# A change to a kernel

A Trainium2 kernel in raw Bass. Each change is traced through the code before it is run; then its result is given, and at the end why.

## The inputs

From the reference program:

~~~python
kernel_name = 'mk_conv_preact_d2_conv_nchw32_r2_99e93e'
_drawn_inputs = setup_inputs
def setup_inputs(seed: int=0):
    np.random.seed(seed)
    _w = jnp.asarray
    def _rec_inputs():
        import jax
        import jax.numpy as jnp
        _gk = jax.random.key(seed)
        x = -0.000125 + 0.9999 * jax.random.normal(jax.random.fold_in(_gk, 1), (16, 32, 128, 128), jnp.float32)
        return x
    x = _rec_inputs()
    def _L0_conv_setup():
        import jax, jax.numpy as jnp
        import numpy as np
        STRIDE = 1
        PADDING = 1
        key = jax.random.key(seed)
        k1, k2 = jax.random.split(key)
        x = jax.random.normal(k1, (16, 32, 128, 128), dtype=jnp.float32)
        weight = jax.random.normal(k2, (32, 32, 3, 3), dtype=jnp.float32) * 0.05
        threshold = jnp.array([0.04], dtype=jnp.float32)
        return {'x': x, 'weight': weight, 'threshold': threshold}
    _L0_conv_all = _L0_conv_setup()
    _L0_conv_in = {k: v for k, v in _L0_conv_all.items() if k in ('weight', 'threshold')}
    del _L0_conv_all
    def _L1_conv_setup():
        import jax, jax.numpy as jnp
        import numpy as np
        BS, CIN, COUT, H, W, K = (16, 32, 32, 112, 112, 5)
        key = jax.random.key(seed)
        k1, k2 = jax.random.split(key)
        img = jax.random.normal(k1, (BS, CIN, H, W), dtype=jnp.float32)
        kernel = jax.random.uniform(k2, (COUT, CIN, K, K), dtype=jnp.float32, minval=-0.1, maxval=0.1)
        bias = jnp.zeros((COUT,), dtype=jnp.float32)
        return {'img': img, 'kernel': kernel, 'bias': bias}
    _L1_conv_all = _L1_conv_setup()
    _L1_conv_in = {k: v for k, v in _L1_conv_all.items() if k in ('kernel', 'bias')}
    del _L1_conv_all
    return {'x': x, 'L0_conv_weight': _L0_conv_in['weight'], 'L0_conv_threshold': _L0_conv_in['threshold'], 'L1_conv_kernel': _L1_conv_in['kernel'], 'L1_conv_bias': _L1_conv_in['bias']}
def setup_inputs(seed=0):
    import zlib
    import numpy as np
    out = dict(_drawn_inputs(seed))
    spreads = {'L1_conv_bias': (0.0, 0.1)}
    factors = {}
    for name, (base, spread) in spreads.items():
        noise = np.random.default_rng([zlib.crc32(name.encode()), seed]).standard_normal(out[name].shape)
        drawn = base * np.exp(spread * noise) if base else spread * noise
        out[name] = jnp.asarray(drawn.astype(out[name].dtype))
    for name, factor in factors.items():
        out[name] = (out[name] * factor).astype(out[name].dtype)
    return out
~~~

## The kernel

This version passes the check below. Lines that stand in the diff are not repeated here, as marked.

~~~python
from contextlib import ExitStack
import concourse.bass as bass
import concourse.mybir as mybir
F32 = mybir.dt.float32
F16 = mybir.dt.float16
U32 = mybir.dt.uint32
ALU = mybir.AluOpType
ACT = mybir.ActivationFunctionType
AX = mybir.AxisListType
C = 32
Q = 4
P = Q * C
K3, K5 = 3, 5
GROUP = 2
EPS = 1e-5
SLOTS = 8
BANKS = 4
B_MEAN, B_VAR, B_SETUP = 4, 5, 6
PIX = 2.0 ** 7
LOW = 2.0 ** 11
WTOP = 2.0 ** 14
class Image:
    def __init__(self, k, c):
        self.k, self.c = k, c
    def __add__(self, d):
        return Image(self.k, self.c + d)
    def number(self):
        return self.c if isinstance(self.k, int) and self.k == 0 else 2 * self.k + self.c
    def buffer(self):
# ... lines 30 to 41 stand in the diff
        def sem(name):
            return ctx.enter_context(nc.semaphore(name))
        x_odd = sbuf("x_odd", [P, NJ + 1, W])
        x_even = sbuf("x_even", [P, 2, NJ, W])
        mid = sbuf("mid", [P, 2, NJ, W])
        conv_out = sbuf("conv_out", [P, BANKS, JS, W])
        a_hi = sbuf("a_hi", [P, NJ + 1, PITCH], F16)
        a_lo = sbuf("a_lo", [P, NJ + 1, PITCH], F16)
        b_hi = sbuf("b_hi", [P, NJ, PITCH], F16)
# ... lines 51 to 56 stand in the diff
        bn = sbuf("bn", [P, 2, SLOTS, 6])
        mv = sbuf("mv", [P, 2, 2])
        gmean = sbuf("gmean", [P, 2])
        spread = sbuf("spread", [P, 2])
        gvar = sbuf("gvar", [P, 2])
        root = sbuf("root", [P, 2])
        rinv = sbuf("rinv", [P, 2])
        newton = sbuf("newton", [P, 2])
        gscale = sbuf("gscale", [P, 2])
        zrow = sbuf("zrow", [C, W])
        carrier = sbuf("carrier", [P, 2])
        w3 = sbuf("w3", [P, C, T3])
        w5 = sbuf("w5", [P, C, T5])
        w3n = sbuf("w3n", [P, C, T3])
        parts3 = [sbuf(f"w3_{n}", [P, C, T3], F16) for n in ("hi", "his", "lo")]
        parts5 = [sbuf(f"w5_{n}", [P, C, T5], F16) for n in ("hi", "his", "lo")]
        thr = sbuf("thr", [P, 1])
        bias = sbuf("bias", [P, 1])
        ones = sbuf("ones", [P, P])
        score = sbuf("score", [P, T3])
        mask = sbuf("mask", [P, T3])
        mask0 = sbuf("mask0", [P, T3])
        small = sbuf("small", [P, 8])
        bound = sbuf("bound", [P, 2])
        power = sbuf("power", [P, 2])
        wfac = sbuf("wfac", [P, 2])
# ... lines 83 to 89 stand in the diff
        wchain = sem("wchain")
        ones_set = sem("ones_set")
        zeroed = sem("zeroed")
        w_summed = sem("w_summed")
        w3_split = sem("w3_split")
        w5_split = sem("w5_split")
        s3_set = sem("s3_set")
        placed = sem("placed")
        odd_in = sem("odd_in")
        even_in = [sem("even_in0"), sem("even_in1")]
        stored = [sem("stored0"), sem("stored1")]
        c1_done = sem("c1_done")
        c1_read = sem("c1_read")
        c2_done = sem("c2_done")
        c2_read = sem("c2_read")
        out_added = sem("out_added")
        bn_x = sem("bn_x")
        bn_mid = sem("bn_mid")
        stat_ready = sem("stat_ready")
        mean_mixed = sem("mean_mixed")
        spread_ready = sem("spread_ready")
        var_mixed = sem("var_mixed")
        var_ready = sem("var_ready")
        root_ready = sem("root_ready")
        gstep = sem("gstep")
# ... lines 115 to 133 stand in the diff
            turn(Image(0, -1), first=True)
            turn(Image(0, 0))
            turn(Image(0, 1), inner=True)
            turn(Image(0, 2), inner=True)
            with eng.Fori(0, (N - 4) // 2) as k:
                turn(Image(k, 3), inner=True)
                turn(Image(k, 4), inner=True)
            turn(Image(0, N - 1), last=True)
            turn(Image(0, N), end=True)
        def rows(image, r):
            return image.rearrange("c (j q) w -> q c j w", q=Q)[r]
# ... lines 145 to 157 stand in the diff
                                      rows(x[im.number()], q)).then_inc(even_in[im.buffer()], 16)
            def load_odd(im):
                for q in range(Q):
# ... lines 161 to 174 stand in the diff
                        load_even(i + 2)
                if inner or last or end:
                    o = i + -1
                    for s in range(0, SLOTS, 2):
                        sp.wait_ge(out_added, SLOTS * o.number() + s + 2)
                        for q in range(Q):
                            nc.sync.dma_start(
                                rows(out[o.number()], q)[:, s * JS:(s + 2) * JS, :],
                                mid[q * C:(q + 1) * C, o.buffer(), s * JS:(s + 2) * JS, :],
                            ).then_inc(stored[o.buffer()], 16)
            turn(Image(0, -1), first=True)
            turn(Image(0, 0))
            turn(Image(0, 1), inner=True)
            turn(Image(0, 2), inner=True)
            with sp.Fori(0, (N - 6) // 2) as k:
                turn(Image(k, 3), inner=True)
                turn(Image(k, 4), inner=True)
            turn(Image(0, N - 3), inner=True)
            turn(Image(0, N - 2), inner=True)
            turn(Image(0, N - 1), last=True)
            turn(Image(0, N), end=True)
            for b in range(2):
                sp.wait_ge(stored[b], 16 * Q * (SLOTS // 2) * (N // 2))
        @block.gpsimd
        def _(pool):
            nc.gpsimd.memset(zrow[:, :], 0.0)
# ... lines 201 to 214 stand in the diff
            copies = [0]
            def place(dst, src):
                nc.gpsimd.tensor_copy(dst, src).then_inc(placed, 1)
                copies[0] += 1
# ... lines 219 to 240 stand in the diff
                    m = mid[:, o.buffer(), s * JS:(s + 1) * JS, :]
                    nc.gpsimd.tensor_tensor(m, m, conv_out[:, s % BANKS, :, :], ALU.add).then_inc(out_added, 1)
            with pool.Fori(0, N // 2) as k:
                turn(Image(k, 0))
                turn(Image(k, 1))
        @block.scalar
        def _(act):
            def high(which, j, i):
                if which == 1:
                    n = i + 1
                    act.wait_ge(norm1, ITEMS1 * n.number() + j + 1)
                    if j < 4:
                        src = x_odd[:, j * RUN1:(j + 1) * RUN1, :]
                        dst = a_hi[:, j * RUN1:(j + 1) * RUN1, 2:2 + W]
                    else:
# ... lines 256 to 270 stand in the diff
                        nc.scalar.activation(conv_out[:, s % BANKS, :, :],
                                             psum[:, s % BANKS, :].rearrange("p (j w) -> p j w", j=JS),
                                             ACT.Identity, bias=bias[:, 0:1], scale=unscale[:, 1:2]).then_inc(c2_read, 1)
                    if end:
                        continue
                    if s == 2:
                        act.wait_ge(var_ready, i.number() + 2)
                        c0, c1 = (0, 1) if first else (1, 2) if last else (0, 2)
# ... lines 279 to 340 stand in the diff
                        v = x_odd[:, j * RUN1:(j + 1) * RUN1, :]
                        m, s = gmean[:, 0:1], gscale[:, 0:1]
                    else:
                        v = x_odd[0:C, NJ, :]
                        m, s = gmean[0:C, 0:1], gscale[0:C, 0:1]
# ... lines 346 to 352 stand in the diff
                if which == 1:
                    n = i + 1
                    count = ITEMS1 * n.number() + j + 1
                    dve.wait_ge(hi1, count)
                    if j < 4:
                        part, b0, b1 = slice(0, P), j * RUN1, (j + 1) * RUN1
                    else:
                        part, b0, b1 = slice(0, C), NJ, NJ + 1
# ... lines 361 to 373 stand in the diff
                    nc.vector.scalar_tensor_tensor(m_lo[:, j % 2, :, :], m_hi[:, 1 + j * JS:1 + (j + 1) * JS, 2:2 + W],
                                                   -LOW, norm[:, j % 2, :, :], ALU.mult, ALU.add).then_inc(lo2, 1)
                    dve.wait_ge(lo2, count)
                    for t in range(2):
                        dst = pairs[:, j * JS + t:(j + 1) * JS + t, 1 - t, 2:2 + W]
                        src = slice(2 * C * t, 2 * C * (t + 1))
                        nc.vector.tensor_copy(dst[0:2 * C], m_hi[src, 1 + j * JS:1 + (j + 1) * JS, 2:2 + W])
                        last = nc.vector.tensor_copy(dst[2 * C:P], m_lo[src, j % 2, :, :])
                    last.then_inc(ready2, 1)
# ... lines 383 to 388 stand in the diff
                if not first:
                    if not (isinstance(i.k, int) and i.number() < 2):
                        dve.wait_ge(stored[i.buffer()], 16 * Q * (SLOTS // 2) * i.uses())
                    for s in range(SLOTS):
                        dve.wait_ge(c1_done, SLOTS * i.number() + s + 1)
                        nc.vector.scalar_tensor_tensor(
                            mid[:, i.buffer(), s * JS:(s + 1) * JS, :],
                            psum[:, s % BANKS, :].rearrange("p (j w) -> p j w", j=JS), unscale[:, 0:1],
                            x_even[:, i.buffer(), s * JS:(s + 1) * JS, :], ALU.mult, ALU.add).then_inc(c1_read, 1)
                        if s:
                            stats_mid(s - 1)
# ... lines 400 to 408 stand in the diff
                if not first:
                    dve.wait_ge(bn_mid, SLOTS * (i.number() + 1))
                    nc.vector.memset(carrier[:, 1:2], 0.0)
                    nc.vector.bn_aggr(mv[:, 1, :], bn[:, 1, :, :].rearrange("p s k -> p (s k)")).then_inc(stat_ready, 1)
                dve.wait_ge(stat_ready, 1 if first else 2 * N if last else 2 * i.number() + 3)
                c0, c1 = (0, 1) if first else (1, 2) if last else (0, 2)
                stage = i.number() + 1
                done = [0]
                def step(ins):
                    done[0] += 1
                    ins.then_inc(gstep, 1)
                    dve.wait_ge(gstep, STEPS_G * stage + done[0])
                dve.wait_ge(mean_mixed, stage + 1)
                step(nc.vector.tensor_copy(gmean[:, c0:c1], psum[:, B_MEAN, c0:c1]))
                step(nc.vector.tensor_tensor(spread[:, c0:c1], mv[:, c0:c1, 0], gmean[:, c0:c1], ALU.subtract))
                step(nc.vector.tensor_tensor(spread[:, c0:c1], spread[:, c0:c1], spread[:, c0:c1], ALU.mult))
                nc.vector.tensor_tensor(spread[:, c0:c1], spread[:, c0:c1], mv[:, c0:c1, 1], ALU.add).then_inc(spread_ready, 1)
                dve.wait_ge(var_mixed, stage + 1)
                nc.vector.tensor_scalar(gvar[:, c0:c1], psum[:, B_VAR, c0:c1], EPS, None, ALU.add).then_inc(var_ready, 1)
                dve.wait_ge(root_ready, stage + 1)
                step(nc.vector.reciprocal(rinv[:, c0:c1], root[:, c0:c1]))
                step(nc.vector.tensor_tensor(newton[:, c0:c1], gvar[:, c0:c1], rinv[:, c0:c1], ALU.mult))
                step(nc.vector.tensor_tensor(newton[:, c0:c1], newton[:, c0:c1], rinv[:, c0:c1], ALU.mult))
# ... lines 432 to 448 stand in the diff
            def over_partitions(col, src, n):
                nc.tensor.matmul(psum[:, B_SETUP, col:col + n], ones[:, :], src, start=True, stop=True).then_inc(w_summed, 1)
# ... lines 451 to 462 stand in the diff
                        src = ((a_hi, b_hi), (a_lo, b_lo), (a_hi, b_hi))[p][t]
                        last = nc.tensor.matmul(
                            psum[t * 2 * C:(t + 1) * 2 * C, s % BANKS, :].rearrange("p (j w) -> p j w", j=JS),
                            s3[:, p, dx, :], src[:, s * JS:(s + 1) * JS, 1 + dx:1 + dx + W],
                            start=(m == 0), stop=(m == len(products) - 1))
# ... lines 468 to 483 stand in the diff
                last.then_inc(c2_done, 1)
            def mix_mean(i, c0, c1):
                pe.wait_ge(stat_ready, 2 * N if c0 else 1 if c1 == 1 else 2 * i + 3)
                nc.tensor.matmul(psum[:, B_MEAN, c0:c1], mix[:, :], mv[:, c0:c1, 0], start=True, stop=True).then_inc(mean_mixed, 1)
            def mix_var(i, c0, c1):
                pe.wait_ge(spread_ready, i + 2)
                nc.tensor.matmul(psum[:, B_VAR, c0:c1], mix[:, :], spread[:, c0:c1], start=True, stop=True).then_inc(var_mixed, 1)
            def turn(i, first=False, inner=False, last=False, end=False):
                c0, c1 = (0, 1) if first else (1, 2) if last else (0, 2)
                if not (first or end):
                    for s in range(SLOTS):
                        if s >= BANKS:
                            pe.wait_ge(c1_read, SLOTS * i + s + 1 - BANKS)
                        elif inner and not isinstance(i, int) or last or (isinstance(i, int) and i >= 2):
                            pe.wait_ge(c2_read, SLOTS * (i - 2) + s + 1 + BANKS)
                        conv3(i, s)
                if inner or last or end:
                    for s in range(SLOTS):
                        if s >= BANKS:
                            pe.wait_ge(c2_read, SLOTS * (i - 1) + s + 1 - BANKS)
                        elif end:
                            pe.wait_ge(c2_read, SLOTS * (i - 2) + s + 1 + BANKS)
                        else:
                            pe.wait_ge(c1_read, SLOTS * i + s + 1 + BANKS)
                        conv5(i - 1, s)
                        if s == 0 and not end:
                            mix_mean(i, c0, c1)
                        if s == 1 and not end:
                            mix_var(i, c0, c1)
                else:
                    mix_mean(i, c0, c1)
                    mix_var(i, c0, c1)
# ... lines 516 to 522 stand in the diff
            turn(N - 1, last=True)
            turn(N, end=True)
_INS = ["x", "L0_conv_weight", "L0_conv_threshold", "L1_conv_kernel", "L1_conv_bias"]
def kernel(**inputs):
    import numpy as np
    import concourse.bacc as bacc
    from concourse.bass_utils import run_bass_kernel_spmd as run
    nc = bacc.Bacc("TRN2", target_bir_lowering=False, num_devices=1)
    arrays, args = {}, []
    for name in _INS:
        a = np.ascontiguousarray(inputs[name])
        arrays[name + "_dram"] = a
        args.append(nc.dram_tensor(name + "_dram", a.shape, mybir.dt.from_np(a.dtype), kind="ExternalInput").ap())
    group = (np.arange(P) % C) // GROUP
    mix = (group[:, None] == group[None, :]).astype(np.float32) / (Q * GROUP)
    arrays["mix_dram"] = mix
    args.append(nc.dram_tensor("mix_dram", mix.shape, F32, kind="ExternalInput").ap())
    shape = arrays["x_dram"].shape
    args.append(nc.dram_tensor("out_dram", shape, F32, kind="ExternalOutput").ap())
    two_blocks(nc, *args)
    return run(nc, [arrays], core_ids=[0]).results[0]["out_dram"]
~~~

## The check

Each version is built for the chip and then run in the instruction-level simulator with its race detector on. The run must end, and the outputs must be finite and agree with the reference within bounds. A version can fail by a data race, a semaphore race, a deadlock, NaN or inf, wrong values, a read of memory that it has not written, or a refusal by the build. The simulator fills memory that was never written with NaN and refuses most reads of bytes that still belong to an earlier tile.

## Change 1, to the kernel above

~~~diff
--- before.py
+++ after.py
@@ -30,12 +30,30 @@
         return self.c % 2
     def uses(self):
         return self.k + self.c // 2
+def stationary5():
+    found = []
+    for o in range(2):
+        for d in range(-1, 2):
+            for r in range(2):
+                dy = 2 * d + r - o + K5 // 2
+                if 0 <= dy < K5:
+                    found += [("pair", half + r, d + 1, o, dy, half // 2) for half in (0, 2)]
+                    if d:
+                        found += [("side", 2 * side + r, t, o, dy, side) for t in range(2) if d == 2 * t - 1
+                                  for side in range(2)]
+        for t in range(2):
+            for q in range(Q):
+                dy = q - 2 * t - o + K5 // 2
+                if 0 <= dy < K5:
+                    found.append(("low", q, t, o, dy, 0))
+    return found
 def two_blocks(nc, x, w3_dram, thr_dram, w5_dram, bias_dram, mix_dram, out):
     N, _, H, W = x.shape
     NJ = H // Q
     JS = NJ // SLOTS
     PITCH = W + 4
     T3, T5 = K3 * K3, K5 * K5
+    DX2 = (K5 + 1) // 2
     with ExitStack() as ctx:
         def sbuf(name, shape, dt=F32):
             return ctx.enter_context(nc.sbuf_tensor(name, shape, dt))
@@ -51,6 +69,7 @@
         b_lo = sbuf("b_lo", [P, NJ, PITCH], F16)
         m_hi = sbuf("m_hi", [P, NJ + 2, PITCH], F16)
         pairs = sbuf("pairs", [P, NJ + 1, 2, PITCH], F16)
+        beside = sbuf("beside", [P, NJ + 1, 2, PITCH], F16)
         norm = sbuf("norm", [P, 2, JS, W])
         m_lo = sbuf("m_lo", [P, 2, JS, W], F16)
         mix = sbuf("mix", [P, P])
@@ -83,7 +102,8 @@
         unscale = sbuf("unscale", [P, 2])
         s3 = sbuf("s3", [P, 3, K3, 2 * C], F16)
         s5_pair = sbuf("s5_pair", [P, 3, K5, 2 * C], F16)
-        s5_low = sbuf("s5_low", [P, 2, 2, K5, 2 * C], F16)
+        s5_low = sbuf("s5_low", [P, 2, K5, 2 * C], F16)
+        s5_side = sbuf("s5_side", [P, 2, DX2, 2 * C], F16)
         psum = ctx.enter_context(nc.psum_tensor("psum", [P, 8, 512], F32))
         w_loaded = sem("w_loaded")
         wstep = sem("wstep")
@@ -115,19 +135,23 @@
         pad_set = sem("pad_set")
         norm1 = sem("norm1")
         hi1 = sem("hi1")
+        b_set = sem("b_set")
         lo1 = sem("lo1")
         ready1 = sem("ready1")
         norm2 = sem("norm2")
         hi2 = sem("hi2")
         lo2 = sem("lo2")
         ready2 = sem("ready2")
+        beside2 = sem("beside2")
         RUN1 = NJ // 4
         ITEMS1 = 5
         ITEMS2 = SLOTS
         PLAN = {2: [(1, 0), (2, 0), (2, 1)], 3: [(1, 1), (2, 2)], 4: [(1, 2), (2, 3)],
                 5: [(1, 3), (2, 4)], 6: [(1, 4), (2, 5)], 7: [(2, 6), (2, 7)]}
-        def plan(i_first, i_last):
-            return {s: [t for t in ts if not (t[0] == 2 and i_first) and not (t[0] == 1 and i_last)]
+        def plan(i, first, last):
+            if not first and isinstance(i.k, int) and i.number() == 0:
+                return {2: [(1, j) for j in range(ITEMS1)] + [(2, j) for j in range(ITEMS2)]}
+            return {s: [t for t in ts if not (t[0] == 2 and first) and not (t[0] == 1 and last)]
                     for s, ts in PLAN.items()}
         STEPS_G = 8
         def turns(eng, turn):
@@ -145,13 +169,6 @@
         block = ctx.enter_context(nc.Block())
         @block.sync
         def _(sp):
-            for q in range(Q):
-                part = slice(q * C, (q + 1) * C)
-                sp.dma_start(w3[part, :, :], w3_dram.rearrange("o i a b -> i o (a b)")).then_inc(w_loaded, 16)
-                sp.dma_start(w5[part, :, :], w5_dram.rearrange("o i a b -> i o (a b)")).then_inc(w_loaded, 16)
-                sp.dma_start(bias[part, :], bias_dram.rearrange("(o a) -> o a", a=1)).then_inc(w_loaded, 16)
-            sp.dma_start(thr[:, :], thr_dram.rearrange("(a o) -> a o", a=1).to_broadcast([P, 1])).then_inc(w_loaded, 16)
-            sp.dma_start(mix[:, :], mix_dram).then_inc(w_loaded, 16)
             def load_even(im):
                 for q in range(Q):
                     nc.sync.dma_start(x_even[q * C:(q + 1) * C, im.buffer(), :, :],
@@ -161,14 +178,22 @@
                     first = 1 if q == 0 else 0
                     nc.sync.dma_start(x_odd[q * C:(q + 1) * C, first:first + NJ, :],
                                       rows(x[im.number()], (q + 3) % Q)).then_inc(odd_in, 16)
+            load_even(Image(0, 0))
+            for q in range(Q):
+                part = slice(q * C, (q + 1) * C)
+                sp.dma_start(w3[part, :, :], w3_dram.rearrange("o i a b -> i o (a b)")).then_inc(w_loaded, 16)
+                sp.dma_start(w5[part, :, :], w5_dram.rearrange("o i a b -> i o (a b)")).then_inc(w_loaded, 16)
+                sp.dma_start(bias[part, :], bias_dram.rearrange("(o a) -> o a", a=1)).then_inc(w_loaded, 16)
+            sp.dma_start(thr[:, :], thr_dram.rearrange("(a o) -> a o", a=1).to_broadcast([P, 1])).then_inc(w_loaded, 16)
+            sp.dma_start(mix[:, :], mix_dram).then_inc(w_loaded, 16)
             def turn(i, first=False, inner=False, last=False, end=False):
                 if first:
-                    load_even(i + 1)
                     load_odd(i + 1)
                     load_even(i + 2)
                     return
                 if not (last or end):
                     sp.wait_ge(lo1, ITEMS1 * (i.number() + 1))
+                    sp.wait_ge(b_set, ITEMS1 * (i.number() + 1))
                     load_odd(i + 1)
                     sp.wait_ge(c1_read, SLOTS * (i.number() + 1))
                     if not isinstance(i.k, int) or i.number() < N - 2:
@@ -201,14 +226,16 @@
             for t in (a_hi, a_lo, b_hi, b_lo, m_hi):
                 nc.gpsimd.memset(t[:, :, 0:2], 0.0)
                 nc.gpsimd.memset(t[:, :, PITCH - 2:PITCH], 0.0)
-            nc.gpsimd.memset(pairs[:, :, :, 0:2], 0.0)
-            nc.gpsimd.memset(pairs[:, :, :, PITCH - 2:PITCH], 0.0)
+            for t in (pairs, beside):
+                nc.gpsimd.memset(t[:, :, :, 0:2], 0.0)
+                nc.gpsimd.memset(t[:, :, :, PITCH - 3:PITCH], 0.0)
+                nc.gpsimd.memset(t[:, 0, 0, 2:PITCH - 3], 0.0)
+                nc.gpsimd.memset(t[:, NJ, 1, 2:PITCH - 3], 0.0)
             nc.gpsimd.memset(m_hi[:, 0, 2:2 + W], 0.0)
             nc.gpsimd.memset(m_hi[:, NJ + 1, 2:2 + W], 0.0)
-            nc.gpsimd.memset(pairs[:, 0, 0, 2:2 + W], 0.0)
-            nc.gpsimd.memset(pairs[:, NJ, 1, 2:2 + W], 0.0)
             nc.gpsimd.memset(s5_pair[:, :, :, :], 0.0)
-            nc.gpsimd.memset(s5_low[:, :, :, :, :], 0.0).then_inc(zeroed, 1)
+            nc.gpsimd.memset(s5_side[:, :, :, :], 0.0)
+            nc.gpsimd.memset(s5_low[:, :, :, :], 0.0).then_inc(zeroed, 1)
             pool.wait_ge(w5_split, 3)
             pool.wait_ge(zeroed, 1)
             hi, his, lo = parts5
@@ -219,22 +246,15 @@
                 pool.wait_ge(placed, copies[0])
             def taps(t, part, dy):
                 return t[part, :, dy * K5:(dy + 1) * K5].rearrange("p o t -> p t o")
-            for d in range(-1, 2):
-                for r in range(2):
-                    for o in range(2):
-                        dy = 2 * d + r - o + K5 // 2
-                        if 0 <= dy < K5:
-                            for half, t in ((0, hi), (2, his)):
-                                part = slice((half + r) * C, (half + r + 1) * C)
-                                place(s5_pair[part, d + 1, :, o * C:(o + 1) * C], taps(t, part, dy))
-            for t in range(2):
-                for off in range(2):
-                    for q in range(Q):
-                        for o in range(2):
-                            dy = Q * (off + t - 1) + q - 2 * t - o + K5 // 2
-                            if 0 <= dy < K5:
-                                part = slice(q * C, (q + 1) * C)
-                                place(s5_low[part, t, off, :, o * C:(o + 1) * C], taps(lo, part, dy))
+            for kind, q, at, o, dy, side in stationary5():
+                part, col = slice(q * C, (q + 1) * C), slice(o * C, (o + 1) * C)
+                if kind == "pair":
+                    place(s5_pair[part, at, :, col], taps((hi, his)[side], part, dy))
+                elif kind == "low":
+                    place(s5_low[part, at, :, col], taps(lo, part, dy))
+                else:
+                    src = lo[part, :, dy * K5 + side:(dy + 1) * K5:2].rearrange("p o t -> p t o")
+                    place(s5_side[part, at, 0:DX2 - side, col], src)
             def turn(o):
                 for s in range(SLOTS):
                     pool.wait_ge(c2_read, SLOTS * o.number() + s + 1)
@@ -256,15 +276,31 @@
                         src = x_odd[0:C, NJ, :]
                         dst = a_hi[0:C, NJ, 2:2 + W]
                     nc.scalar.activation(dst, src, ACT.Copy, scale=1.0 / LOW).then_inc(hi1, 1)
+                    b0, b1 = (j * RUN1, (j + 1) * RUN1) if j < 4 else (NJ, NJ + 1)
+                    if j < 4:
+                        nc.scalar.activation(b_hi[0:2 * C, b0:b1, 2:2 + W], x_odd[2 * C:P, b0:b1, :],
+                                             ACT.Copy, scale=1.0 / LOW)
+                    b0 = max(b0, 1)
+                    half = 2 * C if j < 4 else C
+                    nc.scalar.activation(b_hi[2 * C:2 * C + half, b0 - 1:b1 - 1, 2:2 + W], x_odd[0:half, b0:b1, :],
+                                         ACT.Copy, scale=1.0 / LOW).then_inc(b_set, 1)
                 else:
                     act.wait_ge(norm2, ITEMS2 * i.number() + j + 1)
                     nc.scalar.activation(m_hi[:, 1 + j * JS:1 + (j + 1) * JS, 2:2 + W], norm[:, j % 2, :, :],
                                          ACT.Copy, scale=1.0 / LOW).then_inc(hi2, 1)
+                    for t in range(2):
+                        src = norm[2 * C * t:2 * C * (t + 1), j % 2, :, :]
+                        at = slice(j * JS + t, (j + 1) * JS + t)
+                        nc.scalar.activation(beside[0:2 * C, at, 1 - t, 2:2 + W], src, ACT.Copy, scale=1.0 / LOW)
+                        last = nc.scalar.activation(beside[2 * C:P, at, 1 - t, 1:1 + W], src, ACT.Copy, scale=1.0 / LOW)
+                    last.then_inc(beside2, 1)
             def turn(i, first=False, inner=False, last=False, end=False):
                 o = i + -1
-                steps = plan(first, last)
+                steps = plan(i, first, last)
                 for s in range(SLOTS):
                     if inner or last or end:
+                        if s == 0 and isinstance(o.k, int) and o.number() == 0:
+                            act.wait_ge(wstep, 1)
                         act.wait_ge(c2_done, SLOTS * o.number() + s + 1)
                         if s >= BANKS or not (isinstance(o.k, int) and o.number() == 0):
                             act.wait_ge(out_added, SLOTS * o.number() + s + 1 - BANKS)
@@ -279,62 +315,69 @@
                         nc.scalar.activation(root[:, c0:c1], gvar[:, c0:c1], ACT.Sqrt).then_inc(root_ready, 1)
                     for which, j in steps.get(s, []):
                         high(which, j, i)
-            act.wait_ge(wstep, 1)
             turns(act, turn)
         @block.vector
         def _(dve):
             nc.vector.memset(ones[:, :], 1.0).then_inc(ones_set, 1)
             nc.vector.memset(s3[:, :, :, :], 0.0)
-            for t in (a_hi, a_lo):
-                nc.vector.memset(t[C:2 * C, NJ, 2:2 + W], 0.0)
+            for t in (b_hi, b_lo):
+                nc.vector.memset(t[P - C:P, NJ - 1, 2:2 + W], 0.0)
             steps_w = [0]
             def own_step(ins):
                 steps_w[0] += 1
                 ins.then_inc(wchain, 1)
                 dve.wait_ge(wchain, steps_w[0])
-            dve.wait_ge(w_loaded, 16 * 14)
-            own_step(nc.vector.tensor_reduce(score[:, :], w3[:, :, :].rearrange("p o t -> p t o"), AX.X, ALU.add,
-                                             apply_absolute_value=True))
-            own_step(nc.vector.tensor_scalar(small[:, 0:1], thr[:, :], 0.0, None, ALU.max))
-            own_step(nc.vector.tensor_scalar(mask[:, :], score[:, :], 1.0 / C, small[:, 0:1], ALU.mult, ALU.subtract))
-            own_step(nc.vector.tensor_scalar(mask[:, :], mask[:, :], 0.0, None, ALU.is_gt))
-            own_step(nc.vector.tensor_scalar(mask0[:, :], score[:, :], 1.0 / C, 0.0, ALU.mult, ALU.is_gt))
-            own_step(nc.vector.tensor_reduce(small[:, 1:2], mask[:, :], AX.X, ALU.add))
-            dve.wait_ge(w_summed, 1)
-            own_step(nc.vector.tensor_scalar(small[:, 2:3], psum[:, B_SETUP, 0:1], 1.0 / (Q * C * T3), 0.01,
-                                             ALU.mult, ALU.is_le))
-            own_step(nc.vector.scalar_tensor_tensor(mask[:, :], mask0[:, :], small[:, 2:3], mask[:, :], ALU.mult, ALU.max))
-            for t in range(T3):
-                own_step(nc.vector.tensor_scalar(w3n[:, :, t], w3[:, :, t], mask[:, t:t + 1], None, ALU.mult))
-            own_step(nc.vector.tensor_reduce(bound[:, 0:1], w3n[:, :, :].rearrange("p o t -> p (o t)"), AX.X, ALU.max,
-                                             apply_absolute_value=True))
-            own_step(nc.vector.tensor_reduce(bound[:, 1:2], w5[:, :, :].rearrange("p o t -> p (o t)"), AX.X, ALU.max,
-                                             apply_absolute_value=True))
-            dve.wait_ge(w_summed, 2)
-            own_step(nc.vector.tensor_scalar(power[:, :], psum[:, B_SETUP, 8:10], 2.0 ** -100, None, ALU.max))
-            own_step(nc.vector.tensor_scalar(power[:, :].bitcast(U32), power[:, :].bitcast(U32), 0x7F800000, None,
-                                             ALU.bitwise_and))
-            own_step(nc.vector.reciprocal(wfac[:, :], power[:, :]))
-            own_step(nc.vector.tensor_scalar(wfac[:, :], wfac[:, :], WTOP, None, ALU.mult))
-            own_step(nc.vector.tensor_scalar(unscale[:, :], power[:, :], 1.0 / (WTOP * PIX), None, ALU.mult))
-            for w, n, (hi, his, lo), split in ((w3n, 0, parts3, w3_split), (w5, 1, parts5, w5_split)):
+            def input_stats(n):
+                dve.wait_ge(even_in[n.buffer()], 16 * Q * (n.uses() + 1))
+                for s in range(SLOTS):
+                    nc.vector.bn_stats(bn[:, 0, s, :], x_even[:, n.buffer(), s * JS:(s + 1) * JS, :]).then_inc(bn_x, 1)
+            def split_weights(w, n, parts, split):
+                hi, his, lo = parts
                 own_step(nc.vector.tensor_scalar(w[:, :, :], w[:, :, :], wfac[:, n:n + 1], None, ALU.mult))
                 own_step(nc.vector.tensor_copy(hi[:, :, :], w[:, :, :]))
                 nc.vector.tensor_scalar(his[:, :, :], hi[:, :, :], 1.0 / LOW, None, ALU.mult).then_inc(split, 1)
                 nc.vector.tensor_tensor(lo[:, :, :], w[:, :, :], hi[:, :, :], ALU.subtract).then_inc(split, 2)
-            dve.wait_ge(w3_split, 3)
-            for n, t in enumerate(parts3):
-                for q in range(Q):
-                    for o in range(2):
-                        if 0 <= q - o < K3:
-                            part = slice(q * C, (q + 1) * C)
-                            last = nc.vector.tensor_copy(
-                                s3[part, n, :, o * C:(o + 1) * C],
-                                t[part, :, (q - o) * K3:(q - o + 1) * K3].rearrange("p o t -> p t o"))
-            last.then_inc(s3_set, 1)
-            dve.wait_ge(s3_set, 1)
-            nc.vector.memset(small[:, 3:4], 0.0).then_inc(wstep, 1)
-            dve.wait_ge(zeroed, 1)
+            def setup3():
+                dve.wait_ge(w_loaded, 16 * 14)
+                own_step(nc.vector.tensor_reduce(score[:, :], w3[:, :, :].rearrange("p o t -> p t o"), AX.X, ALU.add,
+                                                 apply_absolute_value=True))
+                own_step(nc.vector.tensor_scalar(small[:, 0:1], thr[:, :], 0.0, None, ALU.max))
+                own_step(nc.vector.tensor_scalar(mask[:, :], score[:, :], 1.0 / C, small[:, 0:1], ALU.mult, ALU.subtract))
+                own_step(nc.vector.tensor_scalar(mask[:, :], mask[:, :], 0.0, None, ALU.is_gt))
+                own_step(nc.vector.tensor_scalar(mask0[:, :], score[:, :], 1.0 / C, 0.0, ALU.mult, ALU.is_gt))
+                own_step(nc.vector.tensor_reduce(small[:, 1:2], mask[:, :], AX.X, ALU.add))
+                dve.wait_ge(w_summed, 1)
+                own_step(nc.vector.tensor_scalar(small[:, 2:3], psum[:, B_SETUP, 0:1], 1.0 / (Q * C * T3), 0.01,
+                                                 ALU.mult, ALU.is_le))
+                own_step(nc.vector.scalar_tensor_tensor(mask[:, :], mask0[:, :], small[:, 2:3], mask[:, :], ALU.mult, ALU.max))
+                for t in range(T3):
+                    ins = nc.vector.tensor_scalar(w3n[:, :, t], w3[:, :, t], mask[:, t:t + 1], None, ALU.mult)
+                own_step(ins)
+                own_step(nc.vector.tensor_reduce(bound[:, 0:1], w3n[:, :, :].rearrange("p o t -> p (o t)"), AX.X, ALU.max,
+                                                 apply_absolute_value=True))
+                own_step(nc.vector.tensor_reduce(bound[:, 1:2], w5[:, :, :].rearrange("p o t -> p (o t)"), AX.X, ALU.max,
+                                                 apply_absolute_value=True))
+                dve.wait_ge(w_summed, 2)
+                own_step(nc.vector.tensor_scalar(power[:, :], psum[:, B_SETUP, 8:10], 2.0 ** -100, None, ALU.max))
+                own_step(nc.vector.tensor_scalar(power[:, :].bitcast(U32), power[:, :].bitcast(U32), 0x7F800000, None,
+                                                 ALU.bitwise_and))
+                own_step(nc.vector.reciprocal(wfac[:, :], power[:, :]))
+                own_step(nc.vector.tensor_scalar(wfac[:, :], wfac[:, :], WTOP, None, ALU.mult))
+                own_step(nc.vector.tensor_scalar(unscale[:, :], power[:, :], 1.0 / (WTOP * PIX), None, ALU.mult))
+                split_weights(w3n, 0, parts3, w3_split)
+                dve.wait_ge(w3_split, 3)
+                for n, t in enumerate(parts3):
+                    for q in range(Q):
+                        for o in range(2):
+                            if 0 <= q - o < K3:
+                                part = slice(q * C, (q + 1) * C)
+                                last = nc.vector.tensor_copy(
+                                    s3[part, n, :, o * C:(o + 1) * C],
+                                    t[part, :, (q - o) * K3:(q - o + 1) * K3].rearrange("p o t -> p t o"))
+                last.then_inc(s3_set, 1)
+            def setup5():
+                split_weights(w5, 1, parts5, w5_split)
+                nc.vector.memset(small[:, 3:4], 0.0).then_inc(wstep, 1)
             def normalize(which, j, i):
                 if which == 1:
                     if j < 4:
@@ -346,7 +389,7 @@
                     nc.vector.tensor_scalar(v, v, m, s, ALU.subtract, ALU.mult).then_inc(norm1, 1)
                 else:
                     if j >= 2:
-                        dve.wait_ge(hi2, ITEMS2 * i.number() + j - 1)
+                        dve.wait_ge(beside2, ITEMS2 * i.number() + j - 1)
                     nc.vector.tensor_scalar(norm[:, j % 2, :, :], mid[:, i.buffer(), j * JS:(j + 1) * JS, :],
                                             gmean[:, 1:2], gscale[:, 1:2], ALU.subtract, ALU.mult).then_inc(norm2, 1)
             def low(which, j, i):
@@ -361,13 +404,12 @@
                     nc.vector.scalar_tensor_tensor(a_lo[part, b0:b1, 2:2 + W], a_hi[part, b0:b1, 2:2 + W], -LOW,
                                                    x_odd[part, b0:b1, :], ALU.mult, ALU.add).then_inc(lo1, 1)
                     dve.wait_ge(lo1, count)
-                    for a, b in ((a_hi, b_hi), (a_lo, b_lo)):
-                        if j < 4:
-                            nc.vector.tensor_copy(b[0:2 * C, b0:b1, 2:2 + W], a[2 * C:P, b0:b1, 2:2 + W])
-                        first = max(b0, 1)
-                        last = nc.vector.tensor_copy(b[2 * C:P, first - 1:b1 - 1, 2:2 + W],
-                                                     a[0:2 * C, first:b1, 2:2 + W])
-                    last.then_inc(ready1, 1)
+                    if j < 4:
+                        nc.vector.tensor_copy(b_lo[0:2 * C, b0:b1, 2:2 + W], a_lo[2 * C:P, b0:b1, 2:2 + W])
+                    first = max(b0, 1)
+                    half = 2 * C if j < 4 else C
+                    nc.vector.tensor_copy(b_lo[2 * C:2 * C + half, first - 1:b1 - 1, 2:2 + W],
+                                          a_lo[0:half, first:b1, 2:2 + W]).then_inc(ready1, 1)
                 else:
                     count = ITEMS2 * i.number() + j + 1
                     dve.wait_ge(hi2, count)
@@ -383,6 +425,10 @@
             def turn(i, first=False, inner=False, last=False, end=False):
                 if end:
                     return
+                if first:
+                    setup3()
+                elif isinstance(i.k, int) and i.number() == 0:
+                    setup5()
                 def stats_mid(s):
                     dve.wait_ge(c1_read, SLOTS * i.number() + s + 1)
                     nc.vector.bn_stats(bn[:, 1, s, :], mid[:, i.buffer(), s * JS:(s + 1) * JS, :]).then_inc(bn_mid, 1)
@@ -400,9 +446,6 @@
                     stats_mid(SLOTS - 1)
                 if not last:
                     n = i + 1
-                    dve.wait_ge(even_in[n.buffer()], 16 * Q * (n.uses() + 1))
-                    for s in range(SLOTS):
-                        nc.vector.bn_stats(bn[:, 0, s, :], x_even[:, n.buffer(), s * JS:(s + 1) * JS, :]).then_inc(bn_x, 1)
                     dve.wait_ge(bn_x, SLOTS * (n.number() + 1))
                     nc.vector.memset(carrier[:, 0:1], 0.0)
                     nc.vector.bn_aggr(mv[:, 0, :], bn[:, 0, :, :].rearrange("p s k -> p (s k)")).then_inc(stat_ready, 1)
@@ -432,17 +475,23 @@
                 step(nc.vector.tensor_scalar(newton[:, c0:c1], newton[:, c0:c1], -0.5, 1.5, ALU.mult, ALU.add))
                 step(nc.vector.scalar_tensor_tensor(gscale[:, c0:c1], rinv[:, c0:c1], PIX * LOW, newton[:, c0:c1],
                                                     ALU.mult, ALU.mult))
+                if first:
+                    dve.wait_ge(zeroed, 1)
                 if not last:
                     dve.wait_ge(odd_in, 16 * Q * (stage + 1))
                     nc.vector.tensor_scalar(x_odd[0:C, 0, :], zrow[:, :], gmean[0:C, 0:1], None, ALU.add).then_inc(pad_set, 1)
                     dve.wait_ge(pad_set, stage + 1)
-                steps = plan(first, last)
+                steps = plan(i, first, last)
                 flat = [(s, *t) for s in range(SLOTS) for t in steps.get(s, [])]
+                ahead = not (isinstance(i.k, int) and i.number() > N - 3)
                 for n in range(len(flat) + 1):
                     if n < len(flat):
                         normalize(*flat[n][1:], i)
                     if n:
                         low(*flat[n - 1][1:], i)
+                    if ahead and n == max(len(flat) - 4, 0):
+                        input_stats(i + 2)
+            input_stats(Image(0, 0))
             turns(dve, turn)
         @block.tensor
         def _(pe):
@@ -451,12 +500,13 @@
             pe.wait_ge(ones_set, 1)
             pe.wait_ge(wchain, 6)
             over_partitions(0, small[:, 1:2], 1)
-            pe.wait_ge(wchain, 8 + T3 + 2)
+            pe.wait_ge(wchain, 11)
             over_partitions(8, bound[:, 0:2], 2)
             pe.wait_ge(w_loaded, 16 * 14)
             def conv3(i, s):
                 n = i
                 pe.wait_ge(ready1, ITEMS1 * n + s // 2 + 1 + s % 2)
+                pe.wait_ge(b_set, ITEMS1 * n + s // 2 + 1 + s % 2)
                 products = [(p, dx) for p in range(3) for dx in range(K3)]
                 for m, (p, dx) in enumerate(products):
                     for t in range(2):
@@ -468,16 +518,19 @@
                 last.then_inc(c1_done, 1)
             def conv5(i, s):
                 pe.wait_ge(ready2, ITEMS2 * i + min(s + 2, SLOTS))
+                pe.wait_ge(beside2, ITEMS2 * i + min(s + 2, SLOTS))
                 products = [("pair", d, dx) for d in range(3) for dx in range(K5)]
-                products += [("low", off, dx) for off in range(2) for dx in range(K5)]
+                products += [("low", 0, dx) for dx in range(K5)] + [("side", 0, dx) for dx in range(0, K5, 2)]
                 for m, (kind, d, dx) in enumerate(products):
                     for t in range(2):
                         if kind == "pair":
                             b, h = divmod(t + d, 2)
                             wt, src = s5_pair[:, d, dx, :], pairs[:, s * JS + b:(s + 1) * JS + b, h, dx:dx + W]
+                        elif kind == "low":
+                            wt, src = s5_low[:, t, dx, :], m_hi[:, s * JS + 1:(s + 1) * JS + 1, dx:dx + W]
                         else:
-                            b = t + d
-                            wt, src = s5_low[:, t, d, dx, :], m_hi[:, s * JS + b:(s + 1) * JS + b, dx:dx + W]
+                            wt = s5_side[:, t, dx // 2, :]
+                            src = beside[:, s * JS + t:(s + 1) * JS + t, t, dx:dx + W]
                         last = nc.tensor.matmul(
                             psum[t * 2 * C:(t + 1) * 2 * C, s % BANKS, :].rearrange("p (j w) -> p j w", j=JS),
                             wt, src, start=(m == 0), stop=(m == len(products) - 1))
@@ -516,7 +569,7 @@
             turn(-1, first=True)
             pe.wait_ge(s3_set, 1)
             turn(0)
-            pe.wait_ge(placed, 2 * 10 + 2 * 2 * K5)
+            pe.wait_ge(placed, len(stationary5()))
             turn(1, inner=True)
             with pe.Fori(2, N - 1) as i:
                 turn(i, inner=True)
~~~

### Trace

1. Hunks in diff order.
- `stationary5()`: a list of (kind, q, at, o, dy, side) entries. `DX2` = 3.
- New SBUF: `beside`, `s5_side`. `s5_low` loses one dimension.
- New semaphores `b_set` and `beside2`. `plan(i, first, last)` gets a special list for image 0.
- SP: `load_even(Image(0, 0))` moves ahead of the weights. A `b_set` wait is added before `load_odd`.
- Pool: memsets for `pairs` and `beside` reach from PITCH-3; placements follow `stationary5()`.
- ACT: writes `b_hi` from `x_odd` and `beside` from `norm`. The `wstep` wait moves to turn 1.
- DVE: setup is cut into `setup3`, `setup5` and `split_weights`. `input_stats` is pulled ahead, called at the start for image 0 and as `input_stats(i + 2)` in turns. `b_hi` copies are dropped; the `zeroed` wait moves.
- PE: constants 11 and `len(stationary5())`; `b_set` and `beside2` waits; the "low" and "side" products.

2. Counts on `placed`. Pairs: each o has five legal dy, times two halves, giving 20. Sides: three legal (d, r) per o with d nonzero, times two sides, giving 12. Lows: 3 + 4 for o=0 and 4 + 3 for o=1, giving 14. PE waits for 46 and `place` increments once per entry, so the numbers agree.

3. Counts on `wchain`. Six steps run before the first sum. Then come small[2:3] (7), mask (8), the last `w3n` column (9), and two bounds (10, 11). `pe.wait_ge(wchain, 11)` matches.

4. Space. The large tensors are x_odd 16896, x_even and mid 65536, conv_out 8192, a_* 17424, b_* 16896, m_hi 8976, pairs and beside 34848, norm and m_lo 6144. Weights, stationaries and constants add about 20 KB. The total is near 195,000 bytes, over 15 KiB below the roughly 208 KiB that the Trainium skill's SBUF page gives as usable.

5. `b_hi` contents. For j=0, b0 becomes 1, so `b_hi[64:128, 0:7]` takes `x_odd[0:64, 1:8]`. For j=4, `b_hi[64:96, 31]` takes `x_odd[0:32, 32]`. Partitions 96 to 127 of row 31 come from DVE's memset `t[P - C:P, NJ - 1, 2:2 + W]`. Every row that conv3 reads has a writer. `a_hi[C:2C, NJ]` is no longer cleared, but conv3 reads rows only up to 31.

6. Does ACT overwrite `b_hi` for image i+1 while conv3(i) reads it? ACT waits on `norm1`. DVE issues those normalizations after `dve.wait_ge(c1_done, SLOTS * i.number() + s + 1)` for all eight s. Turn 0 takes the same path, since `not first` holds there. PE reads the new bytes behind `pe.wait_ge(b_set, ...)`: for s=7 the count is 5 items. SP reloads `x_odd` behind both `lo1` and `b_set`, so ACT's extra reads are covered.

7. `beside`. Item j writes h=0 rows 4j+1 to 4j+4 and h=1 rows 4j to 4j+3. conv5 step s reads h=0 rows 4s to 4s+3 and h=1 rows 4s+1 to 4s+4. Row 4j+4 is last read by step j+1. PLAN places (2,j) at step j+1 or later, after ACT's `c2_done` wait for that step. Row 0 of h=0 and row 32 of h=1 are memset; the upper half fills columns 1 to 128, and column 129 is memset. The memsets precede through `zeroed`, DVE and `norm2`.

8. `norm` reuse. Normalize j waits `beside2` at 8i + j - 1, meaning item j-2 is finished. ACT increments it on the last of its four `beside` copies, after `hi2`. In turn 0 both engines walk the same list of 13 items, so no cycle appears there.

9. `wstep` moved. ACT first reads `unscale` and `bias` in turn 1, after `act.wait_ge(wstep, 1)`. DVE raises it in `setup5` in turn 0, which needs nothing from that ACT turn.

10. `input_stats(i + 2)`. Its guard is `ahead = not (isinstance(i.k, int) and i.number() > N - 3)`. Does it stop at the last image, with N = 16? DVE runs through `turns`: images -1, 0, 1, 2, then `eng.Fori(0, (N - 4) // 2)` with k = 0 to 5, then 15 and 16.
- Turn -1: flat has 5 items and stats for image 1 are issued at n = 1. The load was issued by SP's first turn.
- k = 0: images 3 and 4 take stats for 5 and 6.
- k = 5: images 13 and 14 ask for 15 and 16. Image 14 is `Image(k, 4)`, whose `k` is the loop variable, not an int. The guard is evaluated once for the loop body, so `ahead` is True.

11. What image 16 waits for. `Image(k, 4) + 2` is `Image(k, 6)`: buffer 0, `uses()` = k + 3 = 8. The wait is `even_in[0] >= 16 * Q * 9` = 576. At image 14 itself the same formula gave 64 * 8 = 512, which is reached.

12. Does SP ever supply the ninth load? SP uses its own loop, `sp.Fori(0, (N - 6) // 2)`, images 3 to 12, then `Image(0, N - 3)` and `Image(0, N - 2)` as ints. `load_even(i + 2)` stands under `not isinstance(i.k, int) or i.number() < N - 2`. For 13 it loads image 15; for 14, 14 < 14 is False. Buffer 0 receives images 0, 2, ..., 14: eight loads of four DMAs at 16, total 512. Nothing else in the printed code increments `even_in`. The wait for 576 can never be met.

13. Where it stops. In turn 14 `flat` has 13 items, so the call comes at n = 9. DVE blocks with items of that turn unfinished. PE, ACT, Pool and SP stop behind it. The old code took stats only for i+1 under `if not last`, never past image 15.

14. Earlier trips of this call: in turn i, SP loads i+2 after `c1_read` of image i, which DVE has already raised, and SP's preceding stores concern image i-2. `bn[:, 0]` is rewritten after `bn_aggr` and the `stat_ready` wait. These trips proceed.

15. Weighing: layout, counts, space and the new ACT writes all close. The one fault is the guard that does not apply to the looped image 14. It is certain on every schedule: DVE waits for 576 on a semaphore that ends at 512. The forecast is a hang.

Verdict before the run: it deadlocks (chance of passing: 4 in 100).

### Result

The version deadlocked.

~~~text
DeadlockException: Deadlock detected!
simulate(): machine quiescent with 20 timeline(s) still parked — deadlock:
  core 0 I-1279: parked on SemWait { wait: SyncWait { sync_type: semaphore, id: 135, ant_name: Some("norm2"), wait_mode: sem_ge_reg, wait_value: None, wait_reg: Some("Activation_tmp_1276") }, receive_overhead_ns: 8 }
  core 0 I-2500: parked on SemWait { wait: SyncWait { sync_type: semaphore, id: 111, ant_name: Some("even_in0"), wait_mode: sem_ge_reg, wait_value: None, wait_reg: Some("DVE_tmp_2497") }, receive_overhead_ns: 7 }
[cut]
~~~

## Trying a fix

Steps 10 to 12 found this: DVE's `I-2500` is parked on `even_in0`, the looped wait that image 14 turns into 576 against 512 supplied. ACT's `norm2` wait follows from it. Images 13 and 14 must be integer turns, so that the existing guard can see them.

~~~diff
--- before.py
+++ after.py
@@ -160,7 +160,9 @@
             turn(Image(0, 1), inner=True)
             turn(Image(0, 2), inner=True)
-            with eng.Fori(0, (N - 4) // 2) as k:
+            with eng.Fori(0, (N - 6) // 2) as k:
                 turn(Image(k, 3), inner=True)
                 turn(Image(k, 4), inner=True)
+            turn(Image(0, N - 3), inner=True)
+            turn(Image(0, N - 2), inner=True)
             turn(Image(0, N - 1), last=True)
             turn(Image(0, N), end=True)
~~~

The loop now covers images 3 to 12, whose last request is image 14. Image 13 asks for 15, and image 14 fails `ahead` and asks for nothing. The `even_in[0]` wait therefore ends at 512. Counts from `number()`, `buffer()` and `uses()` are unchanged for the peeled images on DVE and ACT. The remaining risk is a data or semaphore race late in the run that the deadlock hid; the printed waits show none. Chance of passing: 88 in 100.

The patched version passed the check.

The pass confirms that with images 13 and 14 peeled no wait for a ninth load is left; it does not test the change's other hunks one by one, and the patched version was not run on a chip. The patch cures the fault: it adds no wait and keeps the early `input_stats` for every image that exists. It gives up two looped turns, now built out separately on DVE and ACT. Only image 14 needs a different answer from the guard; image 13 leaves the loop with it because each trip takes two images. The printed code shows no other place to mend.

## Why change 1 failed

A guard that tests `isinstance(i.k, int)` holds one answer for a whole hardware loop, so a turn at which its answer must change has to stand outside the loop, unless the choice is made by a branch at run time. SP's turns already did so. Before the change DVE's shorter look-ahead ended with `if not last:`, whose flag changes only at the peeled last image.

A chip would hang too (not run); the Trainium skill's hang guide lists unsatisfiable semaphore waits as a cause.

The trace in hindsight. The forecast was right, and by the real cause; steps 10 to 12 decided it.

One side step is false. Step 7 says "PLAN places (2,j) at step j+1 or later"; `7: [(2, 6), (2, 7)]` puts j = 7 at step 7, which is step j, and image 0's special list puts every item at step 2. Both stay safe: the high of (2,7) follows ACT's `c2_done` wait for step 7, the last conv5 step, and turn 0 has no earlier conv5 to protect.

The recounts of `placed` (46), `wchain` (11), 13 items and the stop at n = 9 hold. The patched version passed, so the layout and the moved waits raised no complaint in the simulator.

To carry over. When a prefetch moves one image further ahead behind a guard that tests for a Python int, evaluate that guard for the last trip of the hardware loop and compare the highest wait with the producer's total of increments; the peeled tail, or a branch at run time, must cover every turn whose guard changes.
